# A change to a kernel

A Trainium2 kernel in raw Bass. Each change is traced through the code before it is run; then its result is given, and at the end why.

## The inputs

From the reference program:

~~~python
kernel_name = 'mk_lm_tower_d1_tok_ids2048_r4_dfc9c4'
~~~

The reference program's inputs, by name, type and shape:

~~~text
x: int32 [4, 1024]
L0_tok_W: float32 [32000, 512]
L0_tok_delta_values: float32 [32768]
L0_tok_token_indices: int32 [64]
L0_attn_Wq: float32 [512, 512]
L0_attn_Wk: float32 [512, 128]
L0_attn_Wv: float32 [512, 128]
L0_attn_Wo: float32 [512, 512]
L0_ffn_w1: float32 [2048, 512]
L0_ffn_b1: float32 [2048]
L0_ffn_ln_g: float32 [2048]
L0_ffn_ln_b: float32 [2048]
L0_ffn_w2: float32 [512, 2048]
L0_ffn_b2: float32 [512]
~~~

## The kernel

This version passes the check below. Parts that the changes do not touch are left out, as marked.

~~~python
from contextlib import ExitStack
import concourse.bass as bass
from concourse import mybir
F32 = mybir.dt.float32
BF16 = mybir.dt.bfloat16
I32 = mybir.dt.int32
U32 = mybir.dt.uint32
ALU = mybir.AluOpType
ACT = mybir.ActivationFunctionType
AX = mybir.AxisListType.X
P = 128
BATCH, SEQ = 4, 1024
TOKENS = BATCH * SEQ
VOCAB, D = 32000, 512
N_TRAIN = 64
HEADS, KV_HEADS, HD = 32, 8, 16
REP = HEADS // KV_HEADS
INNER = 2048
EPS = 1e-5
ROUND = 1.5 * 2.0 ** 23
DC = D // P
TB = SEQ // P
NT = TOKENS // P
IC = INNER // P
HC = HEADS * HD // P
BANK = 512
QH = SEQ // BANK
UC = INNER // BANK
Q_PARTS = (0, 0, 0, 1, 1, 2)
K_PARTS = (0, 1, 2, 0, 1, 0)
PART_ROWS = len(Q_PARTS) * HD
MAX_ROWS = 2
# ... lines 33 to 38 stand in the diff
S1_BLOCKS = REP * TB * QH
S1_LEAD = 6
def plan_stage1(share):
    last = (KV_HEADS - 1) * GROUP_ITEMS - S1_LEAD
    rate = S1_BLOCKS * (KV_HEADS - 1) / (sum(share(x) for x in range(last)) or 1)
    done, total = [], 0.0
    for x in range(last):
        total += rate * share(x)
        done.append(total)
    ahead = max(S1_BLOCKS * g - done[g * GROUP_ITEMS - S1_LEAD - 1] for g in range(1, KV_HEADS))
    order, at, used = [], {}, 0
    pending = []
    for x in range(-1, last + 3):
        until = S1_BLOCKS * KV_HEADS if x >= last else int(S1_BLOCKS + ahead + (done[x] if x >= 0 else 0) + 0.999)
        events = [("max", g, S1_BLOCKS) for due, g in pending if due <= x]
        pending = [(due, g) for due, g in pending if due > x]
        for block in range(used, min(until, S1_BLOCKS * KV_HEADS)):
            g, i = divmod(block, S1_BLOCKS)
            events.append(("block", g, i))
            if i == S1_BLOCKS - 1 and g == 0:
                events.append(("max", 0, S1_BLOCKS))
            elif i == S1_BLOCKS - 1:
                pending.append((x + 2, g))
            used = block + 1
        for event in events:
            blocks = used_blocks(order) + (event[0] == "block")
            at.setdefault(x, []).append((len(order),) + event)
            order.append(event + (blocks,))
    return order, at
def used_blocks(order):
    return order[-1][3] if order else 0
class Names:
    pass
def semaphores(nc, stack):
    def sem(name):
        return stack.enter_context(nc.semaphore(name))
# ... lines 75 to 85 left out
    batch = Names()
    batch.gather = gather
    batch.x_row = sem("x_row_loaded")
    batch.idx = sem("indices_copied")
    batch.hot = sem("one_hot_ready")
    batch.delta = sem("delta_in_psum")
    batch.h0 = sem("h0_ready")
    batch.h0_stored = sem("h0_stored")
    batch.p_vec = sem("project_vector_chain")
    batch.p_var = sem("variance_ready")
    batch.p_rstd = sem("rstd_ready")
    batch.p_norm = sem("normalised_ready")
    batch.x_tr = sem("x_transposes_in_psum")
    batch.x_t = sem("x_t_ready")
    batch.v_ps = sem("v_in_psum")
    batch.v_sb = sem("v_ready")
    batch.v_const = sem("v_ones_set")
    batch.qk_ps = sem("qk_in_psum")
    batch.qk_hi = sem("qk_high_ready")
    batch.qk_r1 = sem("qk_remainder_ready")
    batch.qk_mid = sem("qk_middle_ready")
    batch.qk_lo = sem("qk_low_ready")
    batch.part_st = [sem(f"qk_parts_stored{i}") for i in range(2)]
    batch.qk_load = [sem(f"qk_parts_loaded{i}") for i in range(QK_SLOTS)]
    batch.ones = sem("score_ones_set")
    batch.s1 = sem("stage1_in_psum")
    batch.s1_read = sem("stage1_read")
    batch.a_vec = sem("attend_vector_chain")
    batch.negmax = sem("negmax_ready")
    batch.mrow = sem("max_rows_ready")
    batch.mrow_st = sem("max_rows_stored")
    batch.mrow_ld = sem("max_rows_loaded")
    batch.s2 = sem("stage2_in_psum")
    batch.exp = sem("exp_ready")
    batch.pv = sem("pv_done")
    batch.o = sem("outputs_ready")
    batch.sum_st = sem("sums_stored")
    batch.sum_ld = sem("sums_loaded")
    batch.rec = sem("reciprocals_ready")
    batch.rec_st = sem("reciprocals_stored")
    batch.rec_ld = sem("reciprocals_loaded")
    batch.on = sem("outputs_normalised")
    batch.at = sem("attn_t_landed")
    batch.f_h = [sem(f"h0_loaded{t}") for t in range(TB)]
    batch.wo = sem("wo_in_psum")
    batch.h1 = sem("h1_ready")
    batch.h1_b2 = sem("h1_plus_b2_ready")
    batch.f_vec = sem("ffn_vector_chain")
    batch.f_pool = sem("ffn_pool_chain")
    batch.g_stats = sem("g_stats_ready")
    batch.y_max = sem("y_absmax_ready")
    batch.f_var = sem("h1_variance_ready")
    batch.f_r0 = sem("h1_rstd_ready")
    batch.x2 = sem("x2_ready")
    batch.x2_ss = sem("x2_squares_ready")
    batch.x2_r = sem("x2_rms_ready")
    batch.xq = sem("xq_ready")
    batch.xq_tr = sem("xq_transposes_in_psum")
    batch.xq_t = sem("xq_t_ready")
    batch.u_ps = sem("u_in_psum")
    batch.u = sem("u_ready")
    batch.tanh = sem("tanh_ready")
    batch.silu = sem("silu_ready")
    batch.gelu = sem("gelu_ready")
    batch.g_var = sem("g_variance_ready")
    batch.y = sem("y_ready")
    batch.y_ss = sem("y_squares_ready")
    batch.y_r = sem("y_rms_ready")
    batch.y_qs = sem("y_scale_ready")
    batch.y_shift = sem("y_shifted_ready")
    batch.yq = sem("yq_ready")
    batch.yq_tr = sem("yq_transposes_in_psum")
    batch.yq_t = sem("yq_t_ready")
    batch.o_ps = sem("ffn_out_in_psum")
    batch.f_o = sem("ffn_out_ready")
    batch.out_st = [sem(f"out_stored{i}") for i in range(4)]
    last = sem("batch_last")
# ... lines 163 to 165 left out
def set_up(nc, S, M, A):
    with ExitStack() as ctx:
        def sb(name, shape, dt=F32):
            return ctx.enter_context(nc.sbuf_tensor(name, shape, dt))
# ... lines 170 to 183 left out
        block = ctx.enter_context(nc.Block())
        @block.sync
        def _(sp):
            sp.dma_start(rows_of_stage(stage, DC), rows_of(A.w1t)).then_inc(S.ffn_w[0], 16)
            sp.dma_start(xc_i[:], A.x_col).then_inc(S.small, 16)
            for half in range(2):
                rows = slice(half * N_TRAIN, (half + 1) * N_TRAIN)
                sp.dma_start(t_i[rows, :], A.tokens).then_inc(S.small, 16)
                sp.dma_start(dl[rows, :], A.delta_t).then_inc(S.small, 16)
            for dst, src in ((M.wq, A.wq), (M.wk, A.wk), (M.wv, A.wv), (M.wo, A.wo)):
                sp.dma_start(dst[:], rows_of(src)).then_inc(S.proj_w, 16)
            for dst, src in ((M.b1, A.b1), (M.ln_g, A.ln_g), (M.ln_b, A.ln_b), (M.b2, A.b2)):
                sp.dma_start(dst[:], src.partition_broadcast(P)).then_inc(S.proj_w, 16)
# ... lines 197 to 200 left out
        def _(pool):
            pool.memset(M.ident[:], 0.0).then_inc(S.const, 1)
            pool.memset(M.neg_half[:], -0.5).then_inc(S.const, 1)
# ... lines 204 to 207 left out
            for w in range(2):
                pool.wait_ge(S.abs_sum, w + 1)
                pool.partition_all_reduce(abs_tot[:, w:w + 1], abs_sum[:, w:w + 1], P,
                                          bass.bass_isa.ReduceOp.add).then_inc(S.abs_tot, 1)
        @block.vector
        def _(dve):
            n = [0]
            def link(ins):
                n[0] += 1
                ins.then_inc(S.vec, 1)
                dve.wait_ge(S.vec, n[0])
# ... lines 219 to 238 left out
            for w, dst in enumerate((M.w1q, M.w2q)):
# ... lines 240 to 242 left out
                dve.tensor_reduce(abs_sum[:, w:w + 1], abs_part[:], AX, ALU.add).then_inc(S.abs_sum, 1)
# ... lines 244 to 247 left out
                link(dve.tensor_scalar(M.w_dq[:, w:w + 1], M.w_mean[:, w:w + 1], 1.0 / 127.0, None, ALU.mult))
                link(dve.tensor_scalar(stage[:], stage[:], w_scale[:, w:w + 1], 1.0, ALU.mult, ALU.min))
                link(dve.tensor_scalar(stage[:], stage[:], -1.0, ROUND, ALU.max, ALU.add))
                last = dve.tensor_scalar(dst[:].rearrange("p c n -> p (c n)"), stage[:], ROUND, None,
                                         ALU.subtract)
# ... lines 253 to 259 stand in the diff
        def ps(name, shape, dt=F32):
            return ctx.enter_context(nc.psum_tensor(name + tag, shape, dt))
        x_i = sb("x_i", [P, SEQ], I32)
        x_f = sb("x_f", [P, SEQ])
        x_n = sb("x_n", [P, SEQ])
        hot = sb("hot", [P, SEQ], BF16)
# ... lines 266 to 268 left out
        veps = sb("p_veps", [P, TB])
        rstd = sb("p_rstd_sb", [P, TB])
        xn = sb("xn", [P, 2, D])
# ... lines 272 to 298 stand in the diff
            pool.wait_ge(S.idx, 1)
            for t in range(TB):
                pool.indirect_dma_start(out=h[:, t, :], out_offset=None, in_=A.W,
                                        in_offset=bass.IndirectOffsetOnAxis(ap=M.idx_b[:, t:t + 1], axis=0),
                                        ).then_inc(S.gather[t], 16)
# ... lines 304 to 318 stand in the diff
            def link(ins):
                n[0] += 1
                ins.then_inc(S.p_vec, 1)
                dve.wait_ge(S.p_vec, n[0])
            dve.wait_ge(S.x_row, 16)
            link(dve.tensor_copy(x_f[:], x_i[:]))
            link(dve.tensor_scalar(x_n[:], x_f[:], 0.0, float(VOCAB), ALU.is_lt, ALU.mult))
            link(dve.tensor_tensor(x_f[:], x_f[:], x_n[:], ALU.add))
            link(dve.tensor_scalar(x_f[:], x_f[:], 0.0, float(VOCAB - 1), ALU.max, ALU.min))
            dve.tensor_scalar(hot[:], x_f[:], M.tok[:], None, ALU.is_equal).then_inc(S.hot, 1)
# ... lines 329 to 335 stand in the diff
                dve.tensor_scalar(veps[:, t:t + 1], mv[:, t, 1:2], EPS, None, ALU.add).then_inc(S.p_var, 1)
            def normalise(t):
                dve.wait_ge(S.p_rstd, t + 1)
                if t >= 2:
                    dve.wait_ge(S.x_tr, t - 1)
                dve.tensor_scalar(xn[:, t % 2, :], h[:, t, :], mv[:, t, 0:1], rstd[:, t:t + 1],
                                  ALU.subtract, ALU.mult).then_inc(S.p_norm, 1)
            def remainder(i):
                scale = HD ** -0.5 if qk_items[i][1] < HC else 1.0
                dve.wait_ge(S.qk_hi, i + 1)
                if i >= 2:
                    dve.wait_ge(S.qk_lo, i - 1)
                dve.scalar_tensor_tensor(out=r1[:, i % 2, :], in0=ps_q[:, i % 2, :], scalar=scale,
                                         in1=parts[:, i % 2, 0, :], op0=ALU.mult,
                                         op1=ALU.subtract).then_inc(S.qk_r1, 1)
            for t in range(TB + 1):
                if t < TB:
# ... lines 353 to 360 stand in the diff
                act.wait_ge(S.x_tr, t + 1)
                act.activation(x_t[:, :, t * P:(t + 1) * P],
                               ps_t[:, t % 2, :].rearrange("p (c t) -> p c t", c=DC), ACT.Copy).then_inc(S.x_t, 1)
            def copy_v(t):
                act.wait_ge(S.v_ps, t + 1)
                if t == 0:
                    act.wait_ge(S.v_const, 2)
                act.activation(M.v[:, t, :, 1:1 + HD],
                               ps_v[:, 0:KV_HEADS * HD].rearrange("p (g d) -> p g d", g=KV_HEADS),
                               ACT.Copy).then_inc(S.v_sb, 1)
            def split(i):
                scale = HD ** -0.5 if qk_items[i][1] < HC else 1.0
                act.wait_ge(S.qk_ps, i + 1)
                if i >= 2:
                    act.wait_ge(S.part_st[i % 2], i // 2 * 16)
# ... lines 376 to 393 stand in the diff
                if t >= 2:
                    pe.wait_ge(S.x_t, t - 1)
                for c in range(DC):
                    last = pe.transpose(ps_t[:, t % 2, c * P:(c + 1) * P], xn[:, t % 2, c * P:(c + 1) * P],
                                        M.ident[:])
                last.then_inc(S.x_tr, 1)
            def values(t):
                pe.wait_ge(S.x_t, t + 1)
                if t >= 1:
                    pe.wait_ge(S.v_sb, t)
                for c in range(DC):
                    last = pe.matmul(ps_v[:, 0:KV_HEADS * HD], x_t[:, c, t * P:(t + 1) * P], M.wv[:, c, :],
                                     start=(c == 0), stop=(c == DC - 1))
                last.then_inc(S.v_ps, 1)
            def queries_keys(i):
                half, m = qk_items[i]
                w = M.wq[:, :, m * P:(m + 1) * P] if m < HC else M.wk[:]
                if i >= 2:
                    pe.wait_ge(S.qk_r1, i - 1)
                for c in range(DC):
                    last = pe.matmul(ps_q[:, i % 2, :], w[:, c, :], x_t[:, c, half * BANK:(half + 1) * BANK],
                                     start=(c == 0), stop=(c == DC - 1))
# ... lines 416 to 543 stand in the diff
                    ffn.rms_x2(t)
                for t in beside(AT_NORM + 2, x):
                    ffn.add_b2(t)
                for t in beside(AT_SILU, x):
                    ffn.silu(t)
                for t in beside(AT_STATS_G + UC, x):
# ... lines 550 to 556 stand in the diff
            def link(ins):
# ... lines 558 to 600 stand in the diff
                    ffn.stats_h1(t)
# ... lines 602 to 620 left out
                for t in beside(AT_QUANT_Y, x):
# ... lines 622 to 636 stand in the diff
                    act.wait_ge(S.pv, tile - 1)
                act.wait_ge(S.s2, x + 1)
                act.activation(probs[:, tile % 2, 2 * pair:2 * pair + 2, :], ps_s2[:, x % 2, :, :],
# ... lines 640 to 642 left out
            for x in range(ITEMS):
# ... lines 644 to 656 left out
                for half in range(2):
                    for t in beside(AT_YT + 2 * half + 1, x):
                        ffn.copy_yq_t(t, half)
                if x >= SEG_ITEMS and x % SEG_ITEMS == 1:
                    outputs(x // SEG_ITEMS - 1)
# ... lines 662 to 689 stand in the diff
                    pe.wait_ge(S.mrow_ld, 16 * (g + 1))
                if x >= 2:
# ... lines 692 to 699 stand in the diff
                g, kt = tile // TB // QH, tile % TB
                pe.wait_ge(S.exp, 2 * (tile + 1))
                if kt == 0 and tile >= TB:
                    pe.wait_ge(S.o, tile // TB)
                for j in range(REP):
                    last = pe.matmul(ps_o[j * VW:(j + 1) * VW, :], M.v[:, kt, g, :], probs[:, tile % 2, j, :],
                                     start=(kt == 0), stop=(kt == TB - 1), skip_group_check=True)
# ... lines 707 to 719 stand in the diff
                if x % 2 == 1 and x > 1:
                    weigh(x // 2 - 1)
            weigh(ITEMS // 2 - 1)
FFN_PERIOD = 26
# ... lines 724 to 746 left out
def ffn_share(x):
# ... lines 748 to 753 left out
def ffn_uses_at(x):
    pieces = []
    for t in range(TB):
        at = x - FFN_PERIOD * t
# ... lines 758 to 769 left out
    bank, before, last, count = {}, {}, {}, {}
    for use in order:
# ... lines 772 to 774 left out
        bank[use], before[use], last[k] = k, last.get(k), use
    return bank, before
def read_of(S, use):
    kind, t, n = use
# ... lines 779 to 783 left out
    F.bank, F.before = plan
    F.h1 = sb("h1", [P, slots["h1"], D])
    F.at = sb("at", [P, slots["at"], HC, P])
# ... lines 787 to 799 left out
    F.veps, F.r0, F.ss, F.mx = (sb("c_" + n, [P, TB]) for n in ("veps", "r0", "ss", "mx"))
# ... lines 801 to 809 left out
    steps = Names()
# ... lines 811 to 825 left out
    steps.load, steps.store, steps.wait_stores = load, store, wait_stores
    return steps
def ffn_gpsimd(pool, S, M, F):
    steps = Names()
    n = [0]
    def link(ins):
        n[0] += 1
        ins.then_inc(S.f_pool, 1)
        pool.wait_ge(S.f_pool, n[0])
# ... lines 835 to 861 left out
    steps.rstd_h1, steps.rms_x2, steps.add_b2, steps.silu = rstd_h1, rms_x2, add_b2, silu
    steps.scale_g, steps.rms_y = scale_g, rms_y
    return steps
def ffn_vector(dve, S, M, F, link):
    steps = Names()
# ... lines 867 to 935 left out
    steps.residual, steps.stats_h1, steps.norm_x2, steps.max_x2 = residual, stats_h1, norm_x2, max_x2
    steps.scale_x2, steps.quantise_x2, steps.dequantise_u = scale_x2, quantise_x2, dequantise_u
    steps.stats_g, steps.variance_g, steps.max_y = stats_g, variance_g, max_y
    steps.scale_y, steps.quantise_y, steps.finish = scale_y, quantise_y, finish
    return steps
def ffn_scalar(act, S, M, F):
    steps = Names()
# ... lines 943 to 972 left out
    def copy_yq_t(t, half):
# ... lines 974 to 976 left out
        act.activation(F.yq_t[:, t % ys, half * 2 * BANK:(half + 1) * 2 * BANK],
                       F.banks[:, F.bank["yt", t, half], :].bitcast(BF16), ACT.Copy).then_inc(S.yq_t, 1)
    steps.square_x2, steps.copy_xq_t, steps.tanh, steps.gelu = square_x2, copy_xq_t, tanh, gelu
    steps.square_y, steps.round_y, steps.copy_yq_t = square_y, round_y, copy_yq_t
    return steps
def ffn_tensor(pe, S, M, F):
    steps = Names()
    ats, qs, ys = (F.slots[k] for k in ("at", "xq", "yq"))
    def bank(use):
        if F.before[use] is not None:
            pe.wait_ge(*read_of(S, F.before[use]))
        return F.banks[:, F.bank[use], :]
    def project_out(t, c):
# ... lines 990 to 992 left out
        last = pe.matmul(F.banks[:, F.bank["wo", t, 0], :], F.at[:, t % ats, c, :], M.wo[:, c, :],
                         start=(c == 0), stop=(c == HC - 1))
        if c == HC - 1:
            last.then_inc(S.wo, 1)
    def transpose_xq(t):
# ... lines 998 to 1001 left out
        last.then_inc(S.xq_tr, 1)
    def product_1(t, n):
        out = bank(("u", t, n))
        pe.wait_ge(S.xq_t, t + 1)
        for c in range(DC):
            last = pe.matmul(out, F.xq_t[:, t % qs, c * P:(c + 1) * P], M.w1q[:, c, n * BANK:(n + 1) * BANK],
                             start=(c == 0), stop=(c == DC - 1))
        last.then_inc(S.u_ps, 1)
    def transpose_yq(t, half):
        out = bank(("yt", t, half)).bitcast(BF16)
        pe.wait_ge(S.yq, t + 1)
        for c in range(IC // 2):
            ic = half * IC // 2 + c
            last = pe.transpose(out[:, c * P:(c + 1) * P], F.yq[:, t % ys, ic * P:(ic + 1) * P], M.ident_bf[:])
        last.then_inc(S.yq_tr, 1)
    def product_2(t, half):
        if half == 0:
            bank(("f2", t, 0))
        pe.wait_ge(S.yq_t, 2 * t + half + 1)
        for c in range(half * IC // 2, (half + 1) * IC // 2):
            last = pe.matmul(F.banks[:, F.bank["f2", t, 0], :], F.yq_t[:, t % ys, c * P:(c + 1) * P],
                             M.w2q[:, c, :], start=(c == 0), stop=(c == IC - 1), skip_group_check=True)
        if half == 1:
            last.then_inc(S.o_ps, 1)
    def run(kind, t, n, piece):
        if kind == "wo":
            project_out(t, piece)
        elif kind == "xt":
            transpose_xq(t)
        elif kind == "u":
            product_1(t, n)
        elif kind == "yt":
            transpose_yq(t, n)
        else:
            product_2(t, piece)
    steps.run = run
    return steps
def feed_forward(nc, S, M, A, b, tag):
    with ExitStack() as ctx:
        def sb(name, shape, dt=F32):
            return ctx.enter_context(nc.sbuf_tensor(name + tag, shape, dt))
        def steps(*stages):
            return [(stage, s - lag) for s in range(TB + max(lag for _, lag in stages))
                    for stage, lag in stages if 0 <= s - lag < TB]
        banks = ctx.enter_context(nc.psum_tensor("ffn_banks" + tag, [P, 8, BANK], F32))
        kinds = steps(("wo", 0), ("xt", 2), ("u", 2), ("yt", 5), ("f2", 5))
        order = [(kind, t, n) for kind, t in kinds for n in range({"u": UC, "yt": 2}.get(kind, 1))]
        F = ffn_memory(sb, banks, plan_banks(order, {"wo": (0,), "xt": (1,), "u": (2, 3, 4), "yt": (5, 6),
                                                     "f2": (7,)}), slots=FFN_SLOTS_ALONE)
# ... lines 1051 to 1062 stand in the diff
                stage(t)
        @block.vector
        def _(dve):
            n = [0]
            def link(ins):
# ... lines 1068 to 1073 stand in the diff
                    for stage in per_chunk:
                        for c in range(UC):
                            stage(t, c)
                return run
# ... lines 1078 to 1084 left out
        def _(act):
# ... lines 1086 to 1093 left out
        def _(pe):
# ... lines 1095 to 1098 left out
def lm_tower(nc, x_row, x_col, W, delta_t, tokens, wq, wk, wv, wo, w1t, b1, ln_g, ln_b, w2t, b2, out):
    with ExitStack() as ctx:
        setup, batch, batch_range = semaphores(nc, ctx)
        def sb(name, shape, dt=F32):
            return ctx.enter_context(nc.sbuf_tensor(name, shape, dt))
        def dram(name, shape, dt=F32):
            return nc.dram_tensor(name, shape, dt, kind="Internal").ap()
        A = Names()
        A.x_row = x_row
        A.x_col = x_col
        A.W = W
        A.delta_t = delta_t
        A.tokens = tokens
        A.wq = wq
        A.wk = wk
        A.wv = wv
        A.wo = wo
        A.w1t = w1t
        A.b1 = b1
        A.ln_g = ln_g
        A.ln_b = ln_b
        A.w2t = w2t
        A.b2 = b2
        A.out = out
        A.attn_dram = dram("attn_dram", [HEADS * HD, TOKENS])
        A.h_dram = dram("h_dram", [TOKENS, D])
        A.q_dram = dram("q_dram", [3, HC, P, SEQ], BF16)
        A.k_dram = dram("k_dram", [3, P, SEQ], BF16)
        A.max_dram = dram("max_dram", [MAX_ROWS, REP * SEQ], BF16)
        A.sum_dram = dram("sum_dram", [REP * SEQ])
        A.rec_dram = dram("rec_dram", [REP * SEQ])
        M = Names()
        M.ident = sb("ident", [P, P])
        M.ident_bf = sb("ident_bf", [P, P], BF16)
        M.neg_half = sb("neg_half", [P, 1])
        M.round_c = sb("round_c", [P, 1])
        M.idx_all = sb("idx_all", [P, NT], U32)
        M.idx_b = sb("idx_b", [P, TB], U32)
        M.tok = sb("tok", [P, 1])
# ... lines 1138 to 1147 left out
        M.w1q = sb("w1q", [P, DC, INNER], BF16)
        M.w2q = sb("w2q", [P, IC, D], BF16)
# ... lines 1150 to 1163 stand in the diff
    import concourse.bacc as _bacc
    from concourse import mybir as _mybir
# ... lines 1166 to 1189 left out
~~~

## The check

Each version is built for the chip and then run in the instruction-level simulator with its race detector on. The run must end, and the outputs must be finite and agree with the reference within bounds. A version can fail by a data race, a semaphore race, a deadlock, NaN or inf, wrong values, a read of memory that it has not written, or a refusal by the build. The simulator fills memory that was never written with NaN and refuses most reads of bytes that still belong to an earlier tile.

## Change 1, to the kernel above

~~~diff
--- before.py
+++ after.py
@@ -33,6 +33,7 @@
 SCORE_ROWS = PART_ROWS + MAX_ROWS
 VW = 32
 QK_SLOTS = 3
+QK_LOADS = len(Q_PARTS) * 2 * 16
 SEG_ITEMS = TB * REP // 2
 GROUP_ITEMS = QH * SEG_ITEMS
 ITEMS = KV_HEADS * GROUP_ITEMS
@@ -253,7 +254,119 @@
                 last.then_inc(S.w1_read, 1)
 def rows_of_stage(stage, chunks):
     return stage[:].rearrange("p (c n) -> p c n", c=chunks)
-def project(nc, S, M, A, b, tag):
+def attention_memory(nc, ctx, S1, tag):
+    T = Names()
+    T.q6 = [ctx.enter_context(nc.sbuf_tensor(f"q6_{i}" + tag, [SCORE_ROWS, REP, SEQ], BF16)) for i in range(QK_SLOTS)]
+    T.k6 = [ctx.enter_context(nc.sbuf_tensor(f"k6_{i}" + tag, [SCORE_ROWS, SEQ], BF16)) for i in range(QK_SLOTS)]
+    T.half_max = ctx.enter_context(nc.sbuf_tensor("half_max" + tag, [P, 2, S1_BLOCKS], F32))
+    T.neg_max = ctx.enter_context(nc.sbuf_tensor("neg_max" + tag, [P, REP * TB], F32))
+    T.neg_max_bf = ctx.enter_context(nc.sbuf_tensor("neg_max_bf" + tag, [P, MAX_ROWS * REP * TB], BF16))
+    T.max_rows = ctx.enter_context(nc.sbuf_tensor("max_rows" + tag, [MAX_ROWS * REP * TB, P], BF16))
+    T.ps_s1 = ctx.enter_context(nc.psum_tensor("ps_s1" + tag, [P, 2, BANK], F32))
+    T.order, T.at = S1
+    return T
+def stage1_sync(sp, S, A, T):
+    steps = Names()
+    def load_qk(g):
+        slot = g % QK_SLOTS
+        if g >= QK_SLOTS:
+            sp.wait_ge(S.s2, GROUP_ITEMS * (g - QK_SLOTS + 1))
+        m, r0 = g // 2, (g % 2) * REP * HD
+        for i in range(len(Q_PARTS)):
+            rows = slice(i * HD, (i + 1) * HD)
+            src = A.q_dram[Q_PARTS[i], m, r0:r0 + REP * HD, :].rearrange("(j d) t -> d j t", j=REP)
+            sp.dma_start(T.q6[slot][rows], src).then_inc(S.qk_load[slot], 16)
+            sp.dma_start(T.k6[slot][rows], A.k_dram[K_PARTS[i], g * HD:(g + 1) * HD, :],
+                         ).then_inc(S.qk_load[slot], 16)
+    def place_max(g):
+        sp.wait_ge(S.mrow, g + 1)
+        sp.dma_start(A.max_dram.rearrange("r (a t) -> (r a) t", t=P), T.max_rows[:]).then_inc(S.mrow_st, 16)
+        sp.wait_ge(S.mrow_st, 16 * (g + 1))
+        sp.dma_start(T.q6[g % QK_SLOTS][PART_ROWS:SCORE_ROWS].rearrange("r j t -> r (j t)"),
+                     A.max_dram).then_inc(S.mrow_ld, 16)
+    steps.load_qk, steps.place_max = load_qk, place_max
+    return steps
+def stage1_vector(dve, S, T, link):
+    def stage1_max(use, g, i):
+        dve.wait_ge(S.s1, use + 1)
+        dve.tensor_reduce(T.half_max[:, g % 2, i:i + 1], T.ps_s1[:, use % 2, :], AX, ALU.max).then_inc(S.s1_read, 1)
+    def negate(g):
+        dve.wait_ge(S.s1_read, (g + 1) * S1_BLOCKS)
+        link(dve.tensor_reduce(T.neg_max[:], T.half_max[:, g % 2, :].rearrange("p (a h) -> p a h", h=QH), AX,
+                               ALU.max, negate=True))
+        link(dve.tensor_copy(T.neg_max_bf[:, 0:REP * TB], T.neg_max[:]))
+        dve.tensor_tensor(T.neg_max_bf[:, REP * TB:], T.neg_max[:], T.neg_max_bf[:, 0:REP * TB],
+                          ALU.subtract).then_inc(S.negmax, 1)
+    def copy_max_rows(use, g):
+        dve.wait_ge(S.s1, use + 1)
+        if g >= 1:
+            dve.wait_ge(S.mrow_st, 16 * g)
+        dve.tensor_copy(T.max_rows[:], T.ps_s1[:, use % 2, :].bitcast(BF16)[0:MAX_ROWS * REP * TB, 0:P],
+                        ).then_inc(S.mrow, 1)
+    def run(use, kind, g, i):
+        if kind == "max":
+            copy_max_rows(use, g)
+            return
+        stage1_max(use, g, i)
+        if i == S1_BLOCKS - 1:
+            negate(g)
+    return run
+def stage1_tensor(pe, S, M, T):
+    def run(use, kind, g, i):
+        if use >= 2:
+            last_kind, last_g, _, blocks = T.order[use - 2]
+            if last_kind == "max":
+                pe.wait_ge(S.mrow, last_g + 1)
+            else:
+                pe.wait_ge(S.s1_read, blocks)
+        bank, slot = T.ps_s1[:, use % 2, :], g % QK_SLOTS
+        if kind == "max":
+            pe.wait_ge(S.negmax, g + 1)
+            pe.transpose(bank.bitcast(BF16)[0:MAX_ROWS * REP * TB, 0:P], T.neg_max_bf[:],
+                         M.ident_bf[:]).then_inc(S.s1, 1)
+            return
+        if i == 0:
+            pe.wait_ge(S.qk_load[slot], QK_LOADS * (g // QK_SLOTS + 1))
+        j, t, half = i // (TB * QH), i // QH % TB, i % QH
+        pe.matmul(bank, T.q6[slot][0:PART_ROWS, j, t * P:(t + 1) * P],
+                  T.k6[slot][0:PART_ROWS, half * BANK:(half + 1) * BANK], start=True, stop=True).then_inc(S.s1, 1)
+    return run
+def output_sync(sp, S, A, M, first_token, earlier):
+    steps = Names()
+    def spread_sums(g):
+        n = g + earlier
+        sp.dma_start(A.sum_dram.rearrange("(j t) -> j t", j=REP), M.o[0:P:VW, g % 2, :]).then_inc(S.sum_st, 16)
+        sp.wait_ge(S.sum_st, 16 * (n + 1))
+        sp.dma_start(M.sums[:], A.sum_dram.rearrange("(p n) -> p n", p=P)).then_inc(S.sum_ld, 16)
+    def place_reciprocals(g):
+        n = g + earlier
+        sp.wait_ge(S.rec, n + 1)
+        sp.dma_start(A.rec_dram.rearrange("(p n) -> p n", p=P), M.rec[:]).then_inc(S.rec_st, 16)
+        sp.wait_ge(S.rec_st, 16 * (n + 1))
+        if n >= 1:
+            sp.wait_ge(S.on, n)
+        for j in range(REP):
+            sp.dma_start(M.rec_rows[j * VW:(j + 1) * VW, :],
+                         A.rec_dram[j * SEQ:(j + 1) * SEQ].partition_broadcast(VW)).then_inc(S.rec_ld, 16)
+    def place_outputs(g):
+        sp.wait_ge(S.on, g + earlier + 1)
+        for j in range(REP):
+            row = (g * REP + j) * HD
+            sp.dma_start(A.attn_dram[row:row + HD, bass.ds(first_token, SEQ)],
+                         M.on[j * VW + 1:j * VW + 1 + HD, :]).then_inc(S.at, 16)
+    steps.spread_sums, steps.place_reciprocals, steps.place_outputs = spread_sums, place_reciprocals, place_outputs
+    return steps
+def normalise_outputs(pool, S, M, g, n):
+    pool.wait_ge(S.rec_ld, 16 * REP * (n + 1))
+    if n >= 1:
+        pool.wait_ge(S.at, 16 * REP * n)
+    pool.tensor_tensor(M.on[:], M.o[:, g % 2, :], M.rec_rows[:], ALU.mult).then_inc(S.on, 1)
+def reciprocals(dve, S, M, n):
+    dve.wait_ge(S.sum_ld, 16 * (n + 1))
+    if n >= 1:
+        dve.wait_ge(S.rec_st, 16 * n)
+    dve.reciprocal(M.rec[:], M.sums[:]).then_inc(S.rec, 1)
+def project(nc, S, M, A, T, b, tag, with_tail):
     with ExitStack() as ctx:
         def sb(name, shape, dt=F32):
             return ctx.enter_context(nc.sbuf_tensor(name + tag, shape, dt))
@@ -272,27 +385,50 @@
         x_t = sb("x_t", [P, DC, SEQ])
         r1 = sb("r1", [P, 2, BANK])
         parts = sb("parts", [P, 2, 3, BANK], BF16)
-        ps_d = ps("ps_d", [P, 2, BANK])
+        ps_d = ps("ps_d", [P, BANK])
         ps_t = ps("ps_t", [P, 2, BANK])
         ps_v = ps("ps_v", [P, BANK])
         ps_q = ps("ps_q", [P, 2, BANK])
         block = ctx.enter_context(nc.Block())
-        qk_items = [(half, m) for half in range(QH) for m in range(HC + 1)]
-        half_tiles = TB // QH
+        qk_items = [(0, 0), (0, HC), (0, 1), (0, 2), (1, 0), (1, HC), (0, 3), (1, 1), (1, 2), (1, 3)]
+        GROUP0_ITEMS = 6
+        first_tile = TB // QH + 1
+        beside_tiles = TB + 1 - first_tile
+        def item_after(x):
+            i = GROUP0_ITEMS + (x - 2) // 12
+            return i if x % 12 == 2 and i < len(qk_items) else None
+        stage1_uses = T.at[-1]
         @block.sync
         def _(sp):
+            tail = output_sync(sp, S, A, M, b * SEQ - SEQ, 1 - KV_HEADS)
+            if with_tail:
+                tail.spread_sums(KV_HEADS - 1)
             sp.dma_start(x_i[:], A.x_row[bass.ds(b * SEQ, SEQ)].partition_broadcast(P)).then_inc(S.x_row, 16)
             for t in range(TB):
                 sp.wait_ge(S.h0, t + 1)
                 sp.dma_start(A.h_dram[bass.ds(b * SEQ + t * P, P), :], h[:, t, :]).then_inc(S.h0_stored, 16)
+                if with_tail and t == 0:
+                    tail.place_reciprocals(KV_HEADS - 1)
+                if with_tail and t == 3:
+                    tail.place_outputs(KV_HEADS - 1)
+            stage1 = stage1_sync(sp, S, A, T)
             for n, (half, m) in enumerate(qk_items):
                 sp.wait_ge(S.qk_lo, n + 1)
                 cols = slice(half * BANK, (half + 1) * BANK)
                 dst = A.q_dram[:, m, :, cols] if m < HC else A.k_dram[:, :, cols]
                 sp.dma_start(dst.rearrange("s p t -> p s t"), parts[:, n % 2]).then_inc(S.part_st[n % 2], 16)
+                if n == GROUP0_ITEMS - 1:
+                    for i in range(2):
+                        sp.wait_ge(S.part_st[i], GROUP0_ITEMS // 2 * 16)
+                    stage1.load_qk(0)
+            stage1.load_qk(1)
+            stage1.place_max(0)
             sp.wait_ge(S.h0_stored, TB * 16)
             for i in range(2):
                 sp.wait_ge(S.part_st[i], len(qk_items) // 2 * 16)
+            if with_tail:
+                sp.wait_ge(S.at, 16 * REP)
+            sp.wait_ge(S.mrow_ld, 16)
         @block.gpsimd
         def _(pool):
             pool.tensor_copy(M.idx_b[:], M.idx_all[:, bass.ds(b * TB, TB)]).then_inc(S.idx, 1)
@@ -304,15 +440,21 @@
             pool.memset(M.v[:], 0.0).then_inc(S.v_const, 1)
             pool.wait_ge(S.v_const, 1)
             pool.memset(M.v[:, :, :, 0:1], 1.0).then_inc(S.v_const, 1)
-            for t in range(TB):
-                pool.wait_ge(S.p_var, t + 1)
-                pool.tensor_tensor(rstd[:, t:t + 1], veps[:, t:t + 1], M.neg_half[:], ALU.pow).then_inc(S.p_rstd, 1)
-            for n in range(len(qk_items)):
+            def low_part(n):
                 pool.wait_ge(S.qk_mid, n + 1)
                 if n >= 2:
                     pool.wait_ge(S.part_st[n % 2], n // 2 * 16)
                 pool.tensor_tensor(parts[:, n % 2, 2, :], r1[:, n % 2, :], parts[:, n % 2, 1, :],
                                    ALU.subtract).then_inc(S.qk_lo, 1)
+            for t in range(TB):
+                pool.wait_ge(S.p_var, t + 1)
+                pool.tensor_tensor(rstd[:, t:t + 1], veps[:, t:t + 1], M.neg_half[:], ALU.pow).then_inc(S.p_rstd, 1)
+                if with_tail and t == 2:
+                    normalise_outputs(pool, S, M, KV_HEADS - 1, 0)
+                if t > first_tile:
+                    low_part(t - first_tile - 1)
+            for n in range(TB - 1 - first_tile, len(qk_items)):
+                low_part(n)
         @block.vector
         def _(dve):
             n = [0]
@@ -329,7 +471,7 @@
             def embed(t):
                 dve.wait_ge(S.gather[t], b * 16 + 16)
                 dve.wait_ge(S.delta, t + 1)
-                dve.tensor_tensor(h[:, t, :], h[:, t, :], ps_d[:, t % 2, :], ALU.add).then_inc(S.h0, 1)
+                dve.tensor_tensor(h[:, t, :], h[:, t, :], ps_d[:], ALU.add).then_inc(S.h0, 1)
                 dve.wait_ge(S.h0, t + 1)
                 link(dve.bn_stats(stats[:, t, :], h[:, t, :]))
                 link(dve.bn_aggr(mv[:, t, :], stats[:, t, :]))
@@ -353,8 +495,17 @@
                     embed(t)
                 if t >= 1:
                     normalise(t - 1)
-            for i in range(len(qk_items)):
+                if with_tail and t == 0:
+                    reciprocals(dve, S, M, 0)
+                if t > first_tile:
+                    remainder(t - first_tile - 1)
+            for i in range(beside_tiles - 1, GROUP0_ITEMS):
                 remainder(i)
+            stage1 = stage1_vector(dve, S, T, link)
+            for x, (use, kind, g, i) in enumerate(stage1_uses):
+                stage1(use, kind, g, i)
+                if item_after(x) is not None:
+                    remainder(item_after(x))
         @block.scalar
         def _(act):
             def copy_x_t(t):
@@ -376,18 +527,22 @@
                 act.activation(parts[:, i % 2, 0, :], ps_q[:, i % 2, :], ACT.Copy, scale=scale).then_inc(S.qk_hi, 1)
                 act.wait_ge(S.qk_r1, i + 1)
                 act.activation(parts[:, i % 2, 1, :], r1[:, i % 2, :], ACT.Copy).then_inc(S.qk_mid, 1)
-            for t in range(TB):
-                copy_x_t(t)
-                copy_v(t)
-            for i in range(len(qk_items)):
+            for t in range(TB + 1):
+                if t < TB:
+                    copy_x_t(t)
+                if t >= 1:
+                    copy_v(t - 1)
+                if t > first_tile:
+                    split(t - first_tile - 1)
+            for i in range(beside_tiles - 1, len(qk_items)):
                 split(i)
         @block.tensor
         def _(pe):
             def add_delta(t):
-                if t >= 2:
-                    pe.wait_ge(S.h0, t - 1)
-                pe.matmul(ps_d[:, t % 2, :], hot[:, t * P:(t + 1) * P], M.d_hm[:], start=True, stop=False)
-                pe.matmul(ps_d[:, t % 2, :], hot[:, t * P:(t + 1) * P], M.d_lo[:], start=False,
+                if t >= 1:
+                    pe.wait_ge(S.h0, t)
+                pe.matmul(ps_d[:], hot[:, t * P:(t + 1) * P], M.d_hm[:], start=True, stop=False)
+                pe.matmul(ps_d[:], hot[:, t * P:(t + 1) * P], M.d_lo[:], start=False,
                           stop=True).then_inc(S.delta, 1)
             def transposes(t):
                 pe.wait_ge(S.p_norm, t + 1)
@@ -416,128 +571,80 @@
                 last.then_inc(S.qk_ps, 1)
             pe.wait_ge(S.hot, 1)
             add_delta(0)
-            for t in range(TB):
+            for t in range(TB + 1):
                 if t + 1 < TB:
                     add_delta(t + 1)
-                transposes(t)
-                values(t)
-            for i in range(len(qk_items)):
+                if t < TB:
+                    transposes(t)
+                if t >= 1:
+                    values(t - 1)
+                if t >= first_tile:
+                    queries_keys(t - first_tile)
+            for i in range(beside_tiles, GROUP0_ITEMS):
                 queries_keys(i)
-def attend(nc, S, M, A, b, tag, with_ffn):
+            stage1 = stage1_tensor(pe, S, M, T)
+            for x, (use, kind, g, i) in enumerate(stage1_uses):
+                stage1(use, kind, g, i)
+                if item_after(x) is not None:
+                    queries_keys(item_after(x))
+def attend(nc, S, M, A, T, b, tag, with_ffn):
     with ExitStack() as ctx:
         def sb(name, shape, dt=F32):
             return ctx.enter_context(nc.sbuf_tensor(name + tag, shape, dt))
         def ps(name, shape, dt=F32):
             return ctx.enter_context(nc.psum_tensor(name + tag, shape, dt))
-        q6 = [sb(f"q6_{i}", [SCORE_ROWS, REP, SEQ], BF16) for i in range(QK_SLOTS)]
-        k6 = [sb(f"k6_{i}", [SCORE_ROWS, SEQ], BF16) for i in range(QK_SLOTS)]
-        half_max = sb("half_max", [P, 2, S1_BLOCKS])
-        neg_max = sb("neg_max", [P, REP * TB])
-        neg_max_bf = sb("neg_max_bf", [P, MAX_ROWS * REP * TB], BF16)
-        max_rows = sb("max_rows", [MAX_ROWS * REP * TB, P], BF16)
         probs = sb("probs", [P, 2, REP, BANK])
-        o = sb("o", [P, 2, SEQ])
-        on = sb("on", [P, SEQ])
-        sums = sb("sums", [P, REP * SEQ // P])
-        rec = sb("rec", [P, REP * SEQ // P])
-        rec_rows = sb("rec_rows", [P, SEQ])
-        ps_s1 = ps("ps_s1", [P, 2, BANK])
         ps_s2 = ps("ps_s2", [P, 2, 2, BANK])
         ps_o = ps("ps_o", [P, BANK])
         F = None
-        s1_order, s1_at = plan_stage1(ffn_share if with_ffn else lambda x: 1)
+        earlier = 1 if with_ffn else 0
         if with_ffn:
             banks = ps("ffn_banks", [P, 1, BANK])
             order = [use[:3] for x in range(ITEMS) for use in ffn_uses_at(x) if use[3] == 0]
             F = ffn_memory(sb, banks, plan_banks(order, {kind: (0,) for kind in ("wo", "xt", "u", "yt", "f2")}),
                            slots=FFN_SLOTS_BESIDE)
         block = ctx.enter_context(nc.Block())
-        LOADS = len(Q_PARTS) * 2 * 16
         def beside(schedule, x):
             return [t for t in range(TB) if x == schedule + FFN_PERIOD * t] if with_ffn else []
         @block.sync
         def _(sp):
-            def load_qk(g):
-                slot = g % QK_SLOTS
-                if g >= QK_SLOTS:
-                    sp.wait_ge(S.s2, GROUP_ITEMS * (g - QK_SLOTS + 1))
-                m, r0 = g // 2, (g % 2) * REP * HD
-                for i in range(len(Q_PARTS)):
-                    rows = slice(i * HD, (i + 1) * HD)
-                    src = A.q_dram[Q_PARTS[i], m, r0:r0 + REP * HD, :].rearrange("(j d) t -> d j t", j=REP)
-                    sp.dma_start(q6[slot][rows], src).then_inc(S.qk_load[slot], 16)
-                    sp.dma_start(k6[slot][rows], A.k_dram[K_PARTS[i], g * HD:(g + 1) * HD, :],
-                                 ).then_inc(S.qk_load[slot], 16)
-            def place_max(g):
-                sp.wait_ge(S.mrow, g + 1)
-                sp.dma_start(A.max_dram.rearrange("r (a t) -> (r a) t", t=P), max_rows[:]).then_inc(S.mrow_st, 16)
-                sp.wait_ge(S.mrow_st, 16 * (g + 1))
-                sp.dma_start(q6[g % QK_SLOTS][PART_ROWS:SCORE_ROWS].rearrange("r j t -> r (j t)"),
-                             A.max_dram).then_inc(S.mrow_ld, 16)
-            def spread_sums(g):
-                sp.wait_ge(S.o, QH * (g + 1))
-                sp.dma_start(A.sum_dram.rearrange("(j t) -> j t", j=REP), o[0:P:VW, g % 2, :]).then_inc(S.sum_st, 16)
-                sp.wait_ge(S.sum_st, 16 * (g + 1))
-                sp.dma_start(sums[:], A.sum_dram.rearrange("(p n) -> p n", p=P)).then_inc(S.sum_ld, 16)
-            def place_reciprocals(g):
-                sp.wait_ge(S.rec, g + 1)
-                sp.dma_start(A.rec_dram.rearrange("(p n) -> p n", p=P), rec[:]).then_inc(S.rec_st, 16)
-                sp.wait_ge(S.rec_st, 16 * (g + 1))
-                if g >= 1:
-                    sp.wait_ge(S.on, g)
-                for j in range(REP):
-                    sp.dma_start(rec_rows[j * VW:(j + 1) * VW, :],
-                                 A.rec_dram[j * SEQ:(j + 1) * SEQ].partition_broadcast(VW)).then_inc(S.rec_ld, 16)
-            def place_outputs(g):
-                sp.wait_ge(S.on, g + 1)
-                for j in range(REP):
-                    row = (g * REP + j) * HD
-                    sp.dma_start(A.attn_dram[row:row + HD, bass.ds(b * SEQ, SEQ)],
-                                 on[j * VW + 1:j * VW + 1 + HD, :]).then_inc(S.at, 16)
+            stage1 = stage1_sync(sp, S, A, T)
+            outputs = output_sync(sp, S, A, M, b * SEQ, earlier)
             if with_ffn:
                 ffn = ffn_sync(sp, S, A, F, b * SEQ - SEQ)
-            load_qk(0)
-            load_qk(1)
             if with_ffn:
                 ffn.load(0)
-            place_max(0)
             for x in range(ITEMS):
                 g, y = x // GROUP_ITEMS, x % GROUP_ITEMS
                 if y == 1 and g + 2 < KV_HEADS:
-                    load_qk(g + 2)
+                    stage1.load_qk(g + 2)
                 if y == 3 and g >= 1:
-                    spread_sums(g - 1)
+                    sp.wait_ge(S.o, QH * g)
+                    outputs.spread_sums(g - 1)
                 if y == 7 and g >= 1:
-                    place_reciprocals(g - 1)
+                    outputs.place_reciprocals(g - 1)
                 if y == 12 and g >= 1:
-                    place_outputs(g - 1)
+                    outputs.place_outputs(g - 1)
                 for t in beside(AT_LOAD, x):
                     ffn.load(t)
                 for t in beside(AT_FINISH, x):
                     ffn.store(t)
-                for _, kind, group, _ in s1_at.get(x, ()):
+                for _, kind, group, _ in T.at.get(x, ()):
                     if kind == "max":
-                        place_max(group)
-            spread_sums(KV_HEADS - 1)
-            place_reciprocals(KV_HEADS - 1)
-            place_outputs(KV_HEADS - 1)
-            sp.wait_ge(S.at, 16 * REP * KV_HEADS)
+                        stage1.place_max(group)
+            sp.wait_ge(S.at, 16 * REP * (KV_HEADS - 1 + earlier))
             if with_ffn:
                 ffn.wait_stores()
         @block.gpsimd
         def _(pool):
-            def normalise(g):
-                pool.wait_ge(S.rec_ld, 16 * REP * (g + 1))
-                if g >= 1:
-                    pool.wait_ge(S.at, 16 * REP * g)
-                pool.tensor_tensor(on[:], o[:, g % 2, :], rec_rows[:], ALU.mult).then_inc(S.on, 1)
             for slot in range(QK_SLOTS):
-                pool.memset(k6[slot][PART_ROWS:SCORE_ROWS, :], 1.0).then_inc(S.ones, 1)
+                pool.memset(T.k6[slot][PART_ROWS:SCORE_ROWS, :], 1.0).then_inc(S.ones, 1)
             if with_ffn:
                 ffn = ffn_gpsimd(pool, S, M, F)
             for x in range(ITEMS):
                 if x >= GROUP_ITEMS and x % GROUP_ITEMS == 10:
-                    normalise(x // GROUP_ITEMS - 1)
+                    g = x // GROUP_ITEMS - 1
+                    normalise_outputs(pool, S, M, g, g + earlier)
                 for t in beside(AT_STATS, x):
                     ffn.rstd_h1(t)
                 for t in beside(AT_SQUARE_X2, x):
@@ -550,7 +657,6 @@
                     ffn.scale_g(t)
                 for t in beside(AT_SQUARE_Y, x):
                     ffn.rms_y(t)
-            normalise(KV_HEADS - 1)
         @block.vector
         def _(dve):
             n = [0]
@@ -558,43 +664,14 @@
                 n[0] += 1
                 ins.then_inc(S.a_vec, 1)
                 dve.wait_ge(S.a_vec, n[0])
-            def stage1_max(use, g, i):
-                dve.wait_ge(S.s1, use + 1)
-                dve.tensor_reduce(half_max[:, g % 2, i:i + 1], ps_s1[:, use % 2, :], AX,
-                                  ALU.max).then_inc(S.s1_read, 1)
-            def negate(g):
-                dve.wait_ge(S.s1_read, (g + 1) * S1_BLOCKS)
-                link(dve.tensor_reduce(neg_max[:], half_max[:, g % 2, :].rearrange("p (a h) -> p a h", h=QH), AX,
-                                       ALU.max, negate=True))
-                link(dve.tensor_copy(neg_max_bf[:, 0:REP * TB], neg_max[:]))
-                dve.tensor_tensor(neg_max_bf[:, REP * TB:], neg_max[:], neg_max_bf[:, 0:REP * TB],
-                                  ALU.subtract).then_inc(S.negmax, 1)
-            def copy_max_rows(use, g):
-                dve.wait_ge(S.s1, use + 1)
-                if g >= 1:
-                    dve.wait_ge(S.mrow_st, 16 * g)
-                dve.tensor_copy(max_rows[:], ps_s1[:, use % 2, :].bitcast(BF16)[0:MAX_ROWS * REP * TB, 0:P],
-                                ).then_inc(S.mrow, 1)
-            def stage1_at(x):
-                for use, kind, g, i in s1_at.get(x, ()):
-                    if kind == "block":
-                        stage1_max(use, g, i)
-                        if i == S1_BLOCKS - 1:
-                            negate(g)
-                    else:
-                        copy_max_rows(use, g)
-            def reciprocals(g):
-                dve.wait_ge(S.sum_ld, 16 * (g + 1))
-                if g >= 1:
-                    dve.wait_ge(S.rec_st, 16 * g)
-                dve.reciprocal(rec[:], sums[:]).then_inc(S.rec, 1)
+            stage1 = stage1_vector(dve, S, T, link)
             if with_ffn:
                 ffn = ffn_vector(dve, S, M, F, link)
-            stage1_at(-1)
             for x in range(ITEMS):
-                stage1_at(x)
+                for use in T.at.get(x, ()):
+                    stage1(*use)
                 if x >= GROUP_ITEMS and x % GROUP_ITEMS == 6:
-                    reciprocals(x // GROUP_ITEMS - 1)
+                    reciprocals(dve, S, M, x // GROUP_ITEMS - 1 + earlier)
                 for t in beside(AT_RESIDUAL, x):
                     ffn.residual(t)
                 for t in beside(AT_STATS, x):
@@ -622,15 +699,14 @@
                     ffn.quantise_y(t)
                 for t in beside(AT_FINISH, x):
                     ffn.finish(t)
-            reciprocals(KV_HEADS - 1)
         @block.scalar
         def _(act):
             def outputs(seg):
                 g, half = seg // QH, seg % QH
                 act.wait_ge(S.pv, TB * (seg + 1))
                 if g >= 2:
-                    act.wait_ge(S.on, g - 1)
-                act.activation(o[:, g % 2, half * BANK:(half + 1) * BANK], ps_o[:], ACT.Copy).then_inc(S.o, 1)
+                    act.wait_ge(S.on, g - 1 + earlier)
+                act.activation(M.o[:, g % 2, half * BANK:(half + 1) * BANK], ps_o[:], ACT.Copy).then_inc(S.o, 1)
             def exponentials(x):
                 tile, pair = x // 2, x % 2
                 if tile >= 2 and pair == 0:
@@ -662,28 +738,7 @@
             outputs(KV_HEADS * QH - 1)
         @block.tensor
         def _(pe):
-            def stage1_bank(use):
-                if use >= 2:
-                    kind, g, i, blocks = s1_order[use - 2]
-                    if kind == "max":
-                        pe.wait_ge(S.mrow, g + 1)
-                    else:
-                        pe.wait_ge(S.s1_read, blocks)
-            def stage1(uses):
-                for use, kind, g, i in uses:
-                    stage1_bank(use)
-                    slot = g % QK_SLOTS
-                    if kind == "max":
-                        pe.wait_ge(S.negmax, g + 1)
-                        pe.transpose(ps_s1[:, use % 2, :].bitcast(BF16)[0:MAX_ROWS * REP * TB, 0:P], neg_max_bf[:],
-                                     M.ident_bf[:]).then_inc(S.s1, 1)
-                        continue
-                    if i == 0:
-                        pe.wait_ge(S.qk_load[slot], LOADS * (g // QK_SLOTS + 1))
-                    j, t, half = i // (TB * QH), i // QH % TB, i % QH
-                    pe.matmul(ps_s1[:, use % 2, :], q6[slot][0:PART_ROWS, j, t * P:(t + 1) * P],
-                              k6[slot][0:PART_ROWS, half * BANK:(half + 1) * BANK],
-                              start=True, stop=True).then_inc(S.s1, 1)
+            stage1 = stage1_tensor(pe, S, M, T)
             def stage2(x):
                 g, half, kt, pair = x // GROUP_ITEMS, x // SEG_ITEMS % QH, x // 2 % TB, x % 2
                 if x % GROUP_ITEMS == 0:
@@ -692,8 +747,8 @@
                     pe.wait_ge(S.exp, x - 1)
                 slot = g % QK_SLOTS
                 for i in range(2):
-                    last = pe.matmul(ps_s2[:, x % 2, i, :], k6[slot][:, kt * P:(kt + 1) * P],
-                                     q6[slot][:, 2 * pair + i, half * BANK:(half + 1) * BANK],
+                    last = pe.matmul(ps_s2[:, x % 2, i, :], T.k6[slot][:, kt * P:(kt + 1) * P],
+                                     T.q6[slot][:, 2 * pair + i, half * BANK:(half + 1) * BANK],
                                      start=True, stop=True)
                 last.then_inc(S.s2, 1)
             def weigh(tile):
@@ -707,13 +762,14 @@
                 last.then_inc(S.pv, 1)
             if with_ffn:
                 ffn = ffn_tensor(pe, S, M, F)
-            stage1(s1_at[-1])
             pe.wait_ge(S.ones, QK_SLOTS)
             for x in range(ITEMS):
-                uses = s1_at.get(x, ())
-                stage1(uses[:1])
+                uses = T.at.get(x, ())
+                for use in uses[:1]:
+                    stage1(*use)
                 stage2(x)
-                stage1(uses[1:])
+                for use in uses[1:]:
+                    stage1(*use)
                 if with_ffn:
                     for piece in ffn_uses_at(x):
                         ffn.run(*piece)
@@ -1051,12 +1107,18 @@
         block = ctx.enter_context(nc.Block())
         @block.sync
         def _(sp):
+            tail = output_sync(sp, S, A, M, b * SEQ, 1 - KV_HEADS)
+            tail.spread_sums(KV_HEADS - 1)
+            tail.place_reciprocals(KV_HEADS - 1)
+            tail.place_outputs(KV_HEADS - 1)
+            sp.wait_ge(S.at, 16 * REP)
             ffn = ffn_sync(sp, S, A, F, b * SEQ)
             for stage, t in steps((ffn.load, 0), (ffn.store, 7)):
                 stage(t)
             ffn.wait_stores()
         @block.gpsimd
         def _(pool):
+            normalise_outputs(pool, S, M, KV_HEADS - 1, 0)
             ffn = ffn_gpsimd(pool, S, M, F)
             for stage, t in steps((ffn.rstd_h1, 0), (ffn.rms_x2, 1), (ffn.add_b2, 1), (ffn.silu, 2), (ffn.scale_g, 4),
                                   (ffn.rms_y, 5)):
@@ -1068,6 +1130,7 @@
                 n[0] += 1
                 ins.then_inc(S.f_vec, 1)
                 dve.wait_ge(S.f_vec, n[0])
+            reciprocals(dve, S, M, 0)
             ffn = ffn_vector(dve, S, M, F, link)
             def chunks(*per_chunk):
                 def run(t):
@@ -1150,14 +1213,22 @@
         M.w_mean = sb("w_mean", [P, 2])
         M.w_dq = sb("w_dq", [P, 2])
         M.v = sb("v", [P, TB, KV_HEADS, VW])
+        M.o = sb("o", [P, 2, SEQ])
+        M.on = sb("on", [P, SEQ])
+        M.sums = sb("sums", [P, REP * SEQ // P])
+        M.rec = sb("rec", [P, REP * SEQ // P])
+        M.rec_rows = sb("rec_rows", [P, SEQ])
+        def attention(b, tag, later):
+            stage1 = plan_stage1(ffn_share if later else lambda x: 1)
+            with ExitStack() as shared:
+                T = attention_memory(nc, shared, stage1, tag)
+                project(nc, batch, M, A, T, b, tag, with_tail=later)
+                attend(nc, batch, M, A, T, b, tag, with_ffn=later)
+            nc.all_engine_barrier(sems_to_clear=batch_range)
         set_up(nc, setup, M, A)
-        project(nc, batch, M, A, 0, "_first")
-        attend(nc, batch, M, A, 0, "_first", with_ffn=False)
-        nc.all_engine_barrier(sems_to_clear=batch_range)
+        attention(0, "_first", later=False)
         with nc.Fori(1, BATCH) as b:
-            project(nc, batch, M, A, b, "_loop")
-            attend(nc, batch, M, A, b, "_loop", with_ffn=True)
-            nc.all_engine_barrier(sems_to_clear=batch_range)
+            attention(b, "_loop", later=True)
         feed_forward(nc, batch, M, A, BATCH - 1, "_last")
 def kernel(**inputs):
     import numpy as _np
~~~

### Trace

Step 1. Hunks in order.
- Constant `QK_LOADS` = 6*2*16 = 192.
- New helpers: `attention_memory` (q6, k6, half_max, neg_max, neg_max_bf, max_rows, 2 PSUM banks), the stage 1 helpers, `output_sync`, `normalise_outputs`, `reciprocals`.
- `project`: ps_d drops to one bank; `qk_items` is reordered to 10 explicit items; `first_tile`, `beside_tiles` and `item_after` are added.
- `project` sync: tail of the previous batch, `load_qk(0)`, `load_qk(1)`, `place_max(0)`, waits on `S.at` and `S.mrow_ld`.
- `project` gpsimd, vector, scalar, tensor: q/k items move into the tile loop; stage 1 of group 0 follows on vector and tensor.
- `attend`: uses T and M buffers; the last group's output tail is removed and counts gain `earlier`.
- `feed_forward`: gains the tail. `lm_tower`: o, on, sums, rec, rec_rows live in M; `attention` wraps the calls.

Step 2. PSUM. In `project`: ps_d 1, ps_t 2, ps_v 1, ps_q 2, ps_s1 2, which is 8 banks. In `attend`: ps_s1 2, ps_s2 4, ps_o 1, ffn_banks 1, again 8. Both fit. `feed_forward` runs outside the `shared` stack, so its 8 banks are free of T.

Step 3. ps_d with one bank. `add_delta(t)` waits `S.h0 >= t`, so `embed(t-1)` has finished reading. `embed(t)` waits `S.delta >= t + 1`. The bank alternates safely between writer and reader.

Step 4. Constants: TB = 8, QH = 2, HC = 4. `first_tile` = 8//2 + 1 = 5 and `beside_tiles` = 9 - 5 = 4.
Tensor: items 0, 1, 2, 3 at t = 5, 6, 7, 8, then `range(4, 6)`.
Vector: `remainder` 0, 1, 2 at t = 6, 7, 8, then `range(3, 6)`.
Scalar: `split` 0, 1, 2 at t = 6, 7, 8, then `range(3, 10)`.
Gpsimd: `low_part` 0, 1 at t = 6, 7, then `range(2, 10)`.
Each item appears once per engine, in order. Items 6 to 9 follow stage 1 uses x = 2, 14, 26, 38. Counts agree.

Step 5. Data for the items. Items 0 to 3 are of half 0 and read x_t of tiles 0 to 3; PE at t = 5 has passed `values(4)`, which waits `S.x_t >= 5`. Items 4 and 5 are of half 1 and come after `values(7)`, which waits for 8. The reads are covered.

Step 6. Does the interleaving still let every engine advance? First trips, t = 0 to 5, have no q/k work on vector or scalar. DVE runs `embed(0)`; then at t = 1 `embed(1)`, `normalise(0)`. PE runs `add_delta(0)`, `add_delta(1)`, `transposes(0)`; `add_delta(1)` waits h0 >= 1, given by `embed(0)`. Scalar at t = 0 waits x_tr >= 1, given by `transposes(0)`, which needs p_norm >= 1 from `normalise(0)`. This runs.
Middle trip: DVE at t = 5 does `embed(5)`, `normalise(4)`, giving p_norm = 5. PE at t = 4 does `add_delta(5)`, `transposes(4)` (x_tr = 5), `values(3)`. Scalar at t = 4 does `copy_x_t(4)`, `copy_v(3)`. No blockage.

Step 7. Trip t = 6 on vector, where item 0 first appears. PE at t = 5: `add_delta(6)` waits h0 >= 6, from `embed(5)`, and delta reaches 7. DVE at t = 6: `embed(6)` passes on delta >= 7, and `normalise(5)` gives p_norm = 6. Next in the same trip is `remainder(0)`, whose first line is `dve.wait_ge(S.qk_hi, i + 1)`, so qk_hi >= 1.
PE at t = 5 continues: `transposes(5)` makes x_tr = 6, then `values(4)`, then `queries_keys(0)` makes qk_ps = 1. PE at t = 6: `add_delta(7)` waits h0 >= 7, which `embed(6)` gives. Then `transposes(6)` waits `S.p_norm` >= 7.

Step 8. Who raises qk_hi to 1? Only `split(0)` on scalar, at its t = 6. The trip there is `if t < TB: copy_x_t(t)`, then `copy_v(t - 1)`, then `split(t - first_tile - 1)`. `copy_x_t(6)` comes first and its line is `act.wait_ge(S.x_tr, t + 1)`, so x_tr >= 7. That is the seventh `last.then_inc(S.x_tr, 1)`, in `transposes(6)`. It waits p_norm >= 7, the seventh `then_inc(S.p_norm, 1)`, in `normalise(6)`. `normalise(6)` is issued by DVE at t = 7, behind `remainder(0)` of t = 6.
The circle is: DVE `remainder(0)` waits scalar `split(0)`; scalar is held at `copy_x_t(6)`; that waits PE `transposes(6)`; that waits DVE `normalise(6)`, behind `remainder(0)`.

Step 9. Can anything break the circle? A wait holds its own engine's later work. The Trainium skill describes ScalarE and VectorE queues as strict FIFO, and the only reordering it gives is TensorE pulling weight loads ahead. So `split(0)` cannot pass `copy_x_t(6)`, nor `normalise(6)` pass `remainder(0)`. No other printed line raises qk_hi, x_tr or p_norm. The semaphores cannot supply the missing seventh count, with exactly six done. The finding stands: all three engines stop, in the first `project` call, on every schedule.

Step 10. Gpsimd at its t = 6 waits p_var >= 7, which `embed(6)` gives, then `low_part(0)` waits qk_mid >= 1, also behind `split(0)`. It joins the hang but is not needed for it. Sync stops at `S.qk_lo >= 1`.

Step 11. Part stores. After item 5, each slot has 3 stores and the wait asks 3*16 = 48; the final wait asks 5*16. `load_qk(0)` and `load_qk(1)` read m = 0 and k, and both halves are among items 0, 1, 4, 5. This place is sound.

Step 12. Is SBUF refused first? M.o, on, rec_rows, sums and rec add 16.25 KiB through all phases. T adds about 31 KiB to `project`, whose own large buffers are near 60 KiB, beside roughly 90 KiB of weights; that is under 208 KiB. The total for `feed_forward` needs omitted slot counts and cannot be formed. The tail's `spread_sums(KV_HEADS - 1)` reads M.o slot 1 with no wait on `S.o`, leaning on the barrier between batches; it lies far past the stop.

Step 13. Ranking: the four-link wait circle at item 0 is certain and occurs in the first batch, before any tail, stage 1 or `attend` code. A space refusal in the last phase is only a possibility. The forecast is a deadlock.

Verdict before the run: it deadlocks (chance of passing: 3 in 100).

### Result

The version deadlocked.

~~~text
DeadlockException: Deadlock detected!
simulate(): machine quiescent with 18 timeline(s) still parked — deadlock:
  core 0 I-185: parked on SemWait { wait: SyncWait { sync_type: semaphore, id: 122, ant_name: Some("h0_ready"), wait_mode: sem_ge_imm, wait_value: Some(8), wait_reg: None }, receive_overhead_ns: 0 }
  core 0 I-286: parked on SemWait { wait: SyncWait { sync_type: semaphore, id: 136, ant_name: Some("qk_middle_ready"), wait_mode: sem_ge_imm, wait_value: Some(1), wait_reg: None }, receive_overhead_ns: 35 }
  core 0 I-407: parked on SemWait { wait: SyncWait { sync_type: semaphore, id: 134, ant_name: Some("qk_high_ready"), wait_mode: sem_ge_imm, wait_value: Some(1), wait_reg: None }, receive_overhead_ns: 7 }
  core 0 I-633: parked on SemWait { wait: SyncWait { sync_type: semaphore, id: 128, ant_name: Some("x_transposes_in_psum"), wait_mode: sem_ge_imm, wait_value: Some(7), wait_reg: None }, receive_overhead_ns: 8 }
[cut]
~~~

## Trying a fix

Step 8 found it: I-407 parks on `qk_high_ready` 1, I-633 on `x_transposes_in_psum` 7; I-286 awaits `qk_middle_ready` 1, I-185 `h0_ready` 8. The rest is cut. `split(0)` must precede `copy_x_t(6)`; moving `split` one trip earlier keeps the interleaving.

~~~diff
--- before.py
+++ after.py
@@ -533,7 +533,7 @@
                 if t >= 1:
                     copy_v(t - 1)
-                if t > first_tile:
-                    split(t - first_tile - 1)
-            for i in range(beside_tiles - 1, len(qk_items)):
+                if t >= first_tile:
+                    split(t - first_tile)
+            for i in range(beside_tiles, len(qk_items)):
                 split(i)
         @block.tensor
~~~

`split(0)` now waits only for `queries_keys(0)` and for `remainder(0)`, which follows `normalise(5)`; the same order holds for items 1 to 3, and `range(4, 10)` supplies the rest once each. `split(2)` needs the store of item 0, which needs `embed(7)`, already issued before it. The hidden risks are the tail across batches and the early stage 1. No fault was found in the printed lines of these, so passing is likely. Chance of passing: 82 in 100.

The patched version passed the check.

The patched version passed, tail and early stage 1 included; it was not run on a chip. The patch cures the fault and keeps every interleaved item. In exchange, `copy_x_t(6)` now stands behind `split(0)` and `copy_x_t(7)` behind `split(1)`. They already stood behind `remainder(0)` and `remainder(1)`, by way of `normalise(6)` and `normalise(7)`. The cause's "`split(0)` must precede `copy_x_t(6)`" is too strict: issuing `remainder(0)` after `normalise(6)` would also open the circle, provided that `remainder(1)` likewise moves behind `normalise(7)`.

## Why change 1 failed

The deciding rule is that a wait holds the later work of its own engine. The Trainium skill's PSUM page states strict FIFO queues for ScalarE and VectorE, and no early increment exists. Before the change every loop over q/k items stood after its engine's whole tile loop, so no item wait could hold back a tile step. A chip would therefore hang too (not run).

The trace in hindsight. The forecast was right, and steps 7 to 9 decided it by the true cause. Step 10 is right about the gpsimd wait but false in "Sync stops at `S.qk_lo >= 1`": sync must first store all eight tiles, and `embed(7)` never runs, so it is parked on `S.h0` >= 8. The SBUF doubt in step 12 is settled against a build refusal, since the version reached the simulator; its project total used left-out lines. The tail's read of M.o without an `S.o` wait was not reached by the failing run; the patched version has the same lines and passed with the race detector on.

To carry over. When per-item work is merged into a loop over tiles on several in-order engines, place each engine's trip side by side and check that no wait for an item stands ahead of the tile step that its producer engine needs first.
